# A change to a kernel

A Trainium2 kernel in raw Bass. Each change is traced through the code before it is run; then its result is given, and at the end why.

## The inputs

The reference program's inputs, by name, type and shape:

~~~text
x: float32 [32, 100, 128]
ctx_1024: float32 [32, 1444, 128]
mask_BxS2_bf1: bool [32, 1444]
g_xattn: float32 [2]
g_ffn: float32 [2]
L0_xattn_Wq1: float32 [128, 128]
L0_xattn_Wk1: float32 [128, 128]
L0_xattn_Wv1: float32 [128, 128]
L0_xattn_Wq2: float32 [128, 128]
L0_xattn_Wk2: float32 [128, 128]
L0_xattn_Wv2: float32 [128, 128]
L0_xattn_fc1_w: float32 [128, 128]
L0_xattn_fc1_b: float32 [128]
L0_xattn_fc2_w: float32 [128, 128]
L0_xattn_fc2_b: float32 [128]
L0_xattn_ln1_g: float32 [128]
L0_xattn_ln1_b: float32 [128]
L0_xattn_ln2_g: float32 [128]
L0_xattn_ln2_b: float32 [128]
L0_xattn_ln3_g: float32 [128]
L0_xattn_ln3_b: float32 [128]
L0_ffn_w_gate: float32 [512, 128]
L0_ffn_w_up: float32 [512, 128]
L0_ffn_w_down: float32 [128, 512]
L1_xattn_Wq: float32 [128, 128]
L1_xattn_bq: float32 [128]
L1_xattn_Wk: float32 [128, 128]
L1_xattn_bk: float32 [128]
L1_xattn_Wv: float32 [128, 128]
L1_xattn_bv: float32 [128]
L1_xattn_Wo: float32 [128, 128]
L1_xattn_bo: float32 [128]
L1_ffn_Wq: float32 [128, 128]
L1_ffn_bq: float32 [128]
L1_ffn_Wk: float32 [128, 128]
L1_ffn_bk: float32 [128]
L1_ffn_Wv: float32 [128, 128]
L1_ffn_bv: float32 [128]
L1_ffn_Wo: float32 [128, 128]
L1_ffn_bo: float32 [128]
L1_ffn_gW: float32 [128, 8]
L1_ffn_gb: float32 [8]
L1_ffn_W1: float32 [8, 128, 256]
L1_ffn_b1: float32 [8, 256]
L1_ffn_W2: float32 [8, 256, 128]
L1_ffn_b2: float32 [8, 128]
L1_ffn_ln1_g: float32 [128]
L1_ffn_ln1_b: float32 [128]
L1_ffn_ln2_g: float32 [128]
L1_ffn_ln2_b: float32 [128]
~~~

## The kernel

This version passes the check below. Parts that the changes do not touch are left out, as marked.

~~~python
from contextlib import ExitStack
import concourse.bass as bass
from concourse import mybir
F32 = mybir.dt.float32
F32R = mybir.dt.float32r
BF16 = mybir.dt.bfloat16
U8 = mybir.dt.uint8
U32 = mybir.dt.uint32
ALU = mybir.AluOpType
ACT = mybir.ActivationFunctionType
AX = mybir.AxisListType
D = 128
T = 100
S = 1444
BATCH = 32
GROUP = 4
GROUPS = BATCH // GROUP
TG = GROUP * T
HEADS, HD = 16, 8
HG = 4
HQ = HEADS * T
# ... lines 22 to 29 left out
INNER = 512
EXPERTS, FF = 8, 256
FT = EXPERTS * FF // D
EPS = 1e-5
DK_SCALE = float(HD) ** -0.5
# ... lines 35 to 46 left out
PAIRS = BATCH // PAIR
A_NORMS, A_TURNS, UNITS = 6, 5, BATCH // GROUP
C_NORMS, C_TURNS = 3, 3
B_LINKS = 11
WNAMES = ["q1T", "k1T", "q2T", "k2T", "v1", "v2", "fc1", "fc2", "xqT", "xkT", "xvT", "xo0", "xo1", "xo2", "xo3", "fq", "fk", "fv", "fo"]
# ... lines 52 to 69 left out
RING = (4, 5, 7)
Q_PARTS = ((0, 136), (136, 132), (268, 132))
Q_JOBS = 3 + HG
PHASES = 5
class Shared:
    pass
SIGNALS = """
att_free att_ready b_chain b_cleared consts_loaded ht_loaded kh_ready kl_ready m_turn_psum mx_ready nm_ready
ones_ready pen_ready0 pen_stored pt_ready pv_done q_ready qbd_ready qexp_ready quotient_ready rd_ready ring_drained
# ... lines 79 to 88 stand in the diff
f1_psum f1_ready f2_psum factors_ready gu_psum gu_used hout_ready inner_ready len1_psum len1_ready len2_ready
max2_ready pT_psum pT_ready quant_ready r2_psum rT2_ready rT_ready r_psum row_ready s1_psum s2_psum s2m_psum scaled1
scaled2 scaled3 sm1_ready v1_psum v1_ready y1_ready y2_ready y3_ready z1_psum z2T_psum z2T_ready z2_psum
""".split()
def build(nc, x, ctxn, ctxt, mask, wpack, cpack, rpack, kpack, w1, w2, b2, wgu, out):
    with ExitStack() as ctx:
        def sb(name, shape, dt=F32):
            return ctx.enter_context(nc.sbuf_tensor(name, shape, dt))
        def dram(name, shape):
            return nc.dram_tensor(name, shape, F32, kind="Internal").ap()
        def places(name, count):
            return [ctx.enter_context(nc.semaphore(f"{name}{p}")) for p in range(count)]
        t = Shared()
        t.sem = {n: ctx.enter_context(nc.semaphore(n)) for n in SIGNALS}
# ... lines 103 to 105 left out
        t.psum = ctx.enter_context(nc.psum_tensor("psum", [D, 8, 512], F32))
        pen_dram = dram("pen_scratch", [BATCH, S])
        x1 = dram("x1_scratch", [T, BATCH, D])
        h3t = dram("h3t_scratch", [D, BATCH * T])
        att = dram("att_scratch", [D, BATCH * PAIRED])
# ... lines 111 to 123 left out
        t.ident = t.K[:, K_ID:K_ID + D]
        t.mask16 = t.K[:, K_M16:K_M16 + HEADS]
# ... lines 126 to 131 left out
        def bank(b, rows=D, cols=512, at=0):
            return t.psum[0:rows, b, at:at + cols]
        def tok_bank(b):
            return t.psum[0:T, b, :].rearrange("p (j d) -> p j d", j=GROUP)
        def ts_(j, n=T):
            return slice(j * n, (j + 1) * n)
# ... lines 138 to 146 left out
        t.w, t.col, t.row, t.bank, t.tok_bank, t.ts_, t.linker = w, col, row, bank, tok_bank, ts_, linker
# ... lines 148 to 151 left out
def setup(nc, t, mask, wpack, cpack, rpack, kpack, b2, wgu, pen_dram):
    with ExitStack() as ctx:
        sem, wscale = t.sem, t.wscale
        WRAW = ctx.enter_context(nc.sbuf_tensor("WRAW", [D, 3 * INNER], F32))
        WTMP = ctx.enter_context(nc.sbuf_tensor("WTMP", [D, 3 * INNER], F32))
        MB = ctx.enter_context(nc.sbuf_tensor("MB0", [BATCH, S], U8))
        PEN = ctx.enter_context(nc.sbuf_tensor("PEN", [BATCH, S], F32))
        PENR = ctx.enter_context(nc.sbuf_tensor("PENR", [BATCH, S], F32R))
        any_key = ctx.enter_context(nc.sbuf_tensor("any_key", [BATCH, 1], F32))
# ... lines 161 to 174 left out
        def _(act):
# ... lines 176 to 180 left out
            for n in range(2):
                act.wait_ge(sem["m_turn_psum"], n + 1)
                nc.scalar.copy(t.M12[:, t.ts_(n, D)], t.bank(n, D, D))
        @block.tensor
        def _(pe):
            mm = nc.tensor.matmul
            pe.wait_ge(sem["consts_loaded"], 112)
            for n, (a, b) in enumerate((("q1T", "k1T"), ("q2T", "k2T"))):
                mm(t.bank(n, D, D), t.w(a), t.w(b), start=True, stop=True).then_inc(sem["m_turn_psum"], 1)
            pe.wait_ge(sem["wsum_ready"], 1)
            pe.wait_ge(sem["ones_ready"], 1)
            mm(t.bank(2, D, 3), t.ones[:, :], wscale[:, 0:3], start=True, stop=True).then_inc(sem["wsum_psum"], 1)
# ... lines 193 to 213 left out
def stage_a(nc, t, x, ctxn, ctxt, x1, h3t):
    with ExitStack() as ctx:
        def sb(name, shape, dt=F32):
            return ctx.enter_context(nc.sbuf_tensor("a_" + name, shape, dt))
        psum, K, wscale, tanhs, ident = t.psum, t.K, t.wscale, t.tanhs, t.ident
        w, col, row, bank, tok_bank = t.w, t.col, t.row, t.bank, t.tok_bank
# ... lines 220 to 222 left out
        sem = {n: nc.alloc_semaphore(name=n) for n in A_SIGNALS}
        ct_loaded, cn_loaded, x_loaded = places("a_ct_loaded", 3), places("a_cn_loaded", 3), places("a_x_loaded", UNITS)
        var, rstd_ready, shifted, normed = (places(n, A_NORMS) for n in ("a_var", "a_rstd", "a_shifted", "a_normed"))
        turned, tokT = places("a_turned", A_TURNS), places("a_tokT", A_TURNS)
        x1_stored, h3t_stored = places("x1_stored", 4), places("h3t_stored", 2)
        XIN = sb("XIN", [T, UNITS, GROUP, D])
        Y = sb("Y", [T, UNITS, GROUP, D])
        RT = sb("RT", [D, UNITS, TG])
        CT = sb("CT", [D, 3, SPAD])
        CN = sb("CN", [D, 3, KT, D])
        P = sb("P", [D, 2 * SPAD + 2 * KT * T])
# ... lines 234 to 242 left out
        AQ = sb("AQ", [T, 2, INNER])
        AQT = sb("AQT", [D, 2, TG], BF16)
# ... lines 245 to 251 left out
        rsum = sb("rsum", [T, BATCH])
# ... lines 253 to 262 left out
        PJ = P[0:T, 0:2 * SPAD].rearrange("p (m k) -> p m k", m=2)
        PTA = P[:, 2 * SPAD:].rearrange("p (m k t) -> p m k t", m=2, k=KT)
        RT1 = P[:, 0:2 * TG].rearrange("p (m c) -> p m c", m=2)
        VS = P[0:T, 2 * TG:2 * TG + 2 * INNER].rearrange("p (m j d) -> p m j d", m=2, j=GROUP)
# ... lines 267 to 274 left out
        def ticks(steps, count):
            for tick in range(count):
                for step, lag in steps:
                    if 0 <= tick - lag < UNITS:
                        step(tick - lag)
        @block.sync
        def _(sp):
# ... lines 282 to 286 left out
            for u in range(UNITS):
                sp.dma_start(XIN[:, u, :, :], x[:, u * GROUP:(u + 1) * GROUP, :]).then_inc(x_loaded[u], 16)
            sp.wait_ge(sem["a_cleared"], 1)
            for m in range(BATCH):
# ... lines 291 to 293 left out
            for u in range(UNITS + 1):
                if u < UNITS:
# ... lines 296 to 300 left out
            for place in range(4):
                sp.wait_ge(x1_stored[place], 16 * UNITS // 4)
            for place in range(2):
                sp.wait_ge(h3t_stored[place], 16 * UNITS // 2)
        @block.gpsimd
        def _(pool):
            pl = nc.gpsimd
            pl.memset(half[:, :], -0.5)
            pl.memset(CT[:, :, S:SPAD], 0.0)
            pl.memset(zeros[:, :, 3:4], 0.5)
            pl.tensor_tensor(bias2[:, :], t.R[:, RROW["ln2b"]:RROW["ln2b"] + D], t.R[:, RROW["fc2b"]:RROW["fc2b"] + D], ALU.add)
            pl.iota(key_pos[:, :], [[1, SPAD]], base=-SPAD, channel_multiplier=0,
                    allow_small_or_imprecise_dtypes=True).then_inc(sem["a_cleared"], 1)
            pool.wait_ge(sem["a_cleared"], 1)
            def rstd(k):
                def step(u):
                    pool.wait_ge(var[k], u + 1)
                    pl.tensor_tensor(rs[:, k, u % 2, :], ve[:, k, u % 2, :], half[:, :], ALU.pow).then_inc(rstd_ready[k], 1)
                return step
            def gain1(u):
                pool.wait_ge(normed[1], u + 1)
                pl.tensor_tensor(Y[:, u, :, :], Y[:, u, :, :], row("ln1g"), ALU.mult).then_inc(sem["scaled1"], 1)
                pool.wait_ge(sem["scaled1"], u + 1)
                pl.tensor_tensor(Y[:, u, :, :], Y[:, u, :, :], row("ln1b"), ALU.add).then_inc(sem["y1_ready"], 1)
            def gain2(u):
                p = u % 2
                pool.wait_ge(normed[2], u + 1)
                pl.tensor_tensor(Y2[:, p, :, :], Y2[:, p, :, :], row("ln2g"), ALU.mult).then_inc(sem["scaled2"], 1)
                pool.wait_ge(sem["scaled2"], u + 1)
                pl.tensor_tensor(YB[:, p, :, :], Y2[:, p, :, :], bias2[:, :].unsqueeze(1).to_broadcast([T, GROUP, D]), ALU.add)
                pl.tensor_tensor(Y2[:, p, :, :], Y2[:, p, :, :], row("ln2b"), ALU.add).then_inc(sem["y2_ready"], 1)
            def gain3(u):
                p = u % 2
                pool.wait_ge(normed[3], u + 1)
                pl.tensor_tensor(Y3[:, p, :, :], Y3[:, p, :, :], row("ln3g"), ALU.mult).then_inc(sem["scaled3"], 1)
                pool.wait_ge(sem["scaled3"], u + 1)
                pl.tensor_tensor(Y3[:, p, :, :], Y3[:, p, :, :], row("ln3b"), ALU.add).then_inc(sem["y3_ready"], 1)
            ticks(((rstd(0), 0), (gain1, 3), (rstd(1), 2)), UNITS + 3)
            ticks(((gain3, 1), (rstd(2), 0), (gain2, 0), (rstd(4), 1), (rstd(5), 3), (rstd(3), 0)), UNITS + 3)
        @block.scalar
        def _(act):
# ... lines 342 to 350 left out
            def turned0(u):
                act.wait_ge(turned[0], u + 1)
                nc.scalar.copy(HT[:, u % 2, :], bank(0, D, TG)).then_inc(tokT[0], 1)
            def turned1(u):
                act.wait_ge(turned[1], u + 1)
                nc.scalar.copy(HT2[:, u % 2, :], bank(7, D, TG)).then_inc(tokT[1], 1)
# ... lines 357 to 363 left out
            def rotated2(u):
                act.wait_ge(sem["r2_psum"], u + 1)
                nc.scalar.copy(RT[:, u, :], bank(7, D, TG)).then_inc(sem["rT2_ready"], 1)
            def rotated1(u):
                act.wait_ge(sem["r_psum"], u + 1)
                nc.scalar.copy(RT1[:, u % 2, :], bank(1, D, TG)).then_inc(sem["rT_ready"], 1)
                act.wait_ge(sem["v1_psum"], u + 1)
                nc.scalar.copy(VS[:, u % 2, :, :], tok_bank(2)).then_inc(sem["v1_ready"], 1)
            def weights1(u):
                act.wait_ge(sem["e1T_psum"], u + 1)
                nc.scalar.copy(E1T[:, u % 2, :], bank(5, T, TG)).then_inc(sem["e1T_ready"], 1)
# ... lines 375 to 389 left out
            def keep(m, r):
# ... lines 391 to 396 left out
                else:
                    nc.scalar.copy(PTA[:, m % 2, 8:11, :], bank(6, D, 3 * T).rearrange("p (k t) -> p k t", k=3))
                    nc.scalar.copy(PTA[0:REST, m % 2, 11, :], bank(6, REST, T, 3 * T)).then_inc(sem["pT_ready"], 1)
            cut_row(0)
            probabilities(0)
            for m in range(BATCH):
# ... lines 403 to 408 left out
                nc.scalar.copy(RT[:, m // GROUP, t.ts_(m % GROUP)], bank(7, D, T, TG)).then_inc(sem["z2T_ready"], 1)
                if m + 1 < BATCH:
                    probabilities(m + 1)
            def turned2(u):
                act.wait_ge(turned[2], u + 1)
                nc.scalar.copy(HT[:, u % 2, :], bank(0, D, TG)).then_inc(tokT[2], 1)
# ... lines 415 to 417 left out
            def turned3(u):
                act.wait_ge(turned[3], u + 1)
                nc.scalar.activation(HQT[:, u % 2, :], bank(0, D, TG), ACT.Copy, bias=-ROUND).then_inc(tokT[3], 1)
            def turned4(u):
# ... lines 422 to 424 left out
                nc.scalar.copy(HOUT[:, u % 2, :], bank(0, D, TG)).then_inc(sem["hout_ready"], 1)
# ... lines 426 to 457 left out
        def _(pe):
            mm = nc.tensor.matmul
# ... lines 460 to 463 left out
            def lengths(u):
                pe.wait_ge(sem["len1_ready"], u + 1)
                mm(bank(3 + u % 2, T, GROUP, TG), t.ones[0:1, 0:T], len1[:, u % 2, :], start=True, stop=True).then_inc(sem["len1_psum"], 1)
# ... lines 467 to 474 left out
            def project1(u):
                pe.wait_ge(tokT[0], u + 1)
                if u:
                    pe.wait_ge(sem["v1_ready"], u)
                mm(bank(1, D, TG), t.M12[:, 0:D], HT[:, u % 2, :], start=True, stop=True).then_inc(sem["r_psum"], 1)
# ... lines 480 to 482 left out
            def rotate2(u):
                pe.wait_ge(tokT[1], u + 1)
                mm(bank(7, D, TG), t.M12[:, D:2 * D], HT2[:, u % 2, :], start=True, stop=True).then_inc(sem["r2_psum"], 1)
# ... lines 486 to 509 left out
            def scores(m):
                u, j = divmod(m, GROUP)
                if m < 2:
                    pe.wait_ge(sem["rT2_ready"], UNITS)
# ... lines 514 to 525 left out
            def weigh(m, first, last):
                for k in range(first, last):
                    rows = D if k < KT - 1 else REST
                    x_ = mm(bank(7, D, T, TG), CN[0:rows, m % 3, k, :], PTA[0:rows, m % 2, k, :],
# ... lines 530 to 533 left out
            for m in range(BATCH):
# ... lines 535 to 537 left out
                for r in range(3):
# ... lines 539 to 542 left out
                    for k in range(4 * r, 4 * r + 4):
                        rows = D if k < KT - 1 else REST
                        x_ = nc.tensor.transpose(bank(6 + r % 2, rows, T, (k % 4) * T), PJ[:, m % 2, k * D:k * D + rows],
                                                 ident[0:T, 0:T])
                    x_.then_inc(sem["pT_psum"], 1)
# ... lines 548 to 561 left out
            def turn2(u):
# ... lines 563 to 565 left out
                elif u >= 2:
                    pe.wait_ge(tokT[3], u - 1)
                turn(0, Y2[:, u % 2], turned[2])
            def hidden(u):
                pe.wait_ge(tokT[2], u + 1)
                mm(bank(0, D, TG), w("fc1"), HT[:, u % 2, :], start=True, stop=True).then_inc(sem["f1_psum"], 1)
# ... lines 572 to 581 left out
            def turn4(u):
                pe.wait_ge(normed[5], u + 1)
                pe.wait_ge(tokT[3], min(u + 3, UNITS))
                turn(0, U5[:, u % 2], turned[4])
            def gate_up(j):
                def step(u):
                    m = u * GROUP + j
                    if j == 0:
                        pe.wait_ge(tokT[3], u + 1)
# ... lines 591 to 597 left out
            def down(j):
                def step(u):
# ... lines 600 to 603 left out
                    for c in range(4):
                        x_ = nc.tensor.transpose(bank(3, D, T, c * T), AQ[:, m % 2, c * D:(c + 1) * D], ident[0:T, 0:T])
                    x_.then_inc(sem["aqT_psum"], 1)
# ... lines 607 to 609 left out
                    for c in range(4):
                        x_ = mm(bank(2, T, D, j * D), AQT[:, m % 2, t.ts_(c)],
                                t.wq_int[:, 2 * INNER + c * D:2 * INNER + (c + 1) * D], start=(c == 0), stop=(c == 3))
                    x_.then_inc(sem["down_psum"], 1)
# ... lines 614 to 618 left out
            pe.wait_ge(sem["hout_ready"], UNITS)
# ... lines 620 to 773 left out
    after = not last or j + 2 < GROUP
# ... lines 775 to 798 left out
def stage_b(nc, t, ctxt, mask, pen_dram, h3t, att):
    with ExitStack() as ctx:
        def sb(name, shape, dt=F32):
            return ctx.enter_context(nc.sbuf_tensor("b_" + name, shape, dt))
        sem, psum, K, W, xbq = t.sem, t.psum, t.K, t.W, t.xbq
        w, col, bank, ts_ = t.w, t.col, t.bank, t.ts_
# ... lines 805 to 819 left out
        PT = sb("PT", [D, 2, HG, TG])
# ... lines 821 to 914 left out
        def _(pool):
            pl = nc.gpsimd
            pl.memset(part_max[:, :, :], 0.0)
            pl.memset(KS[:, :, :, S:].bitcast(F32), 0.0)
            pl.memset(mx[:, :], 0.0).then_inc(sem["b_cleared"], 1)
# ... lines 920 to 939 left out
            def low_keys(g, j):
# ... lines 941 to 944 left out
                pl.tensor_tensor(KL[:, :], KF[:, 0:S], KH[:, j % 2, :].bitcast(F32), ALU.subtract).then_inc(sem["kl_ready"], 1)
            def divide(g, j):
# ... lines 947 to 957 left out
                pl.tensor_tensor(both, both, bias, ALU.add).then_inc(sem["att_ready"], 1)
            pl.memset(V[:, :, 0:KT - 1, :, 16:32], 1.0)
            pl.memset(V[:, :, KT - 1, :, :], 0.0).then_inc(sem["v_cleared"], 1)
            pool.wait_ge(sem["v_cleared"], 1)
            pl.memset(V[0:REST, :, KT - 1, :, 16:32], 1.0).then_inc(sem["v_cleared"], 1)
# ... lines 963 to 967 left out
            pl.memset(KS[:, 1, :, 0:S].bitcast(F32), 1.0).then_inc(sem["b_cleared"], 1)
# ... lines 969 to 983 left out
        def _(act):
            def high_keys(at, ahead, g, j, c):
# ... lines 986 to 989 left out
                nc.scalar.copy(KH[:, j % 2, at_:at_ + size], KF[:, at_:at_ + size]).then_inc(sem["kh_ready"], 1)
            def value(at, ahead, g, j, i):
# ... lines 992 to 997 left out
                else:
                    nc.scalar.copy(rows_[:, 64:88, 0:16], bank(b, D, 3 * D).rearrange("p (g c) -> p g c", c=16))
                    nc.scalar.copy(rows_[0:REST, 88:96, 0:16],
                                   bank(b, REST, D, 3 * D).rearrange("p (g c) -> p g c", c=16)).then_inc(sem["v_drained"], 1)
            def gather(n):
                act.wait_ge(sem["pv_done"], n * KT)
                wait(act, sem["att_ready"], n - 1)
                nc.scalar.copy(OD[:, :], bank(6, D, PAIRED)).then_inc(sem["att_free"], 1)
            def exponent(n, kt, a):
# ... lines 1007 to 1009 left out
                nc.scalar.activation(PT[:, kt % 2, 2 * a:2 * a + 2, :], psum[:, 2 * a:2 * a + 2, 0:TG],
# ... lines 1011 to 1038 left out
            gather(BATCH)
        @block.tensor
        def _(pe):
            mm = nc.tensor.matmul
            pe.wait_ge(sem["b_cleared"], 2)
            def job(at, ahead, g, j, kind, i):
# ... lines 1045 to 1052 left out
                if kind == "query":
                    if i == 0:
                        pe.wait_ge(sem["ht_loaded"], (g + (j // GROUP + 1)) * 16)
                    if i < 3:
                        c, size = Q_PARTS[i]
                        m = mm(bank(b, D, size), w("xqT"), HT[:, c:c + size], start=True, stop=True)
                    else:
                        c = WSTACK + D * (i - 3)
                        m = mm(bank(b, D, TG), W[:, c:c + D], HT[:, :], start=True, stop=True)
                elif kind == "key":
# ... lines 1063 to 1065 left out
                    m = mm(bank(b, D, size), w("xkT"), CT[:, j % 2, c:c + size], start=True, stop=True)
                elif kind == "result":
                    wait(pe, sem["att_free"], n - 1)
                    pairs = OD[:, :].rearrange("p (b c t) -> p b c t", b=2, c=2)
                    for c in range(2):
                        m = mm(bank(b, D, PAIRED // 2).rearrange("p (b t) -> p b t", b=2),
                               K[:, K_SEL + c * D:K_SEL + (c + 1) * D], pairs[:, :, c, :], start=(c == 0), stop=(c == 1))
                elif kind == "value":
                    for k in range(4 * i, 4 * i + 4):
                        rows = D if k < KT - 1 else REST
                        m = mm(bank(b, rows, D, (k % 4) * D), CT[:, j % 2, k * D:k * D + rows], w("xvT"),
                               start=True, stop=True)
                elif kind == "max":
# ... lines 1079 to 1084 left out
                    if half is None:
                        m = mm(bank(b, 2 * LEFT, size), QBL[:, j % 2, :], KH[:, j % 2, at_:at_ + size], start=True, stop=True)
                    else:
                        rows = slice(ROW * half, ROW * half + ROW)
                        m = mm(bank(b, D, size), QBD[rows, j % 2, tile * D:(tile + 1) * D], KH[rows, j % 2, at_:at_ + size],
                               start=True, stop=True)
                else:
                    pe.wait_ge(sem["mx_ready"], n + 1)
                    m = nc.tensor.transpose(bank(b, QCH, D), mx[:, 0:QCH], t.ident)
                m.then_inc(sem["v_filled" if kind == "value" else "ring_filled"], 1)
            def score_piece(g, j, kt, p):
                n = g * GROUP + j
                half, a = divmod(p, 2)
# ... lines 1098 to 1104 left out
                for s in (2 * a, 2 * a + 1):
                    m = mm(bank(p, D, 2 * T, (s % 2) * 2 * T), KS[rows, j % 2, s, kt * D:(kt + 1) * D],
# ... lines 1107 to 1109 left out
            def weigh(g, j, kt):
# ... lines 1111 to 1115 left out
                for b in range(2):
                    for r in range(4):
                        m = mm(psum[32 * r:32 * r + 32, 6, b * 2 * T:(b + 1) * 2 * T], V[:, j % 2, kt, 4 * b + r, :],
                               PT[:, kt % 2, 2 * b + r // 2, (r % 2) * 2 * T:(r % 2 + 1) * 2 * T],
                               start=(kt == 0 and b == 0), stop=(kt == KT - 1), tile_position=(0, 32 * r),
                               skip_group_check=True)
# ... lines 1122 to 1148 left out
        def _(dve):
# ... lines 1150 to 1155 left out
            def drain(at, ahead, g, j, kind, i):
# ... lines 1157 to 1168 left out
                elif kind == "query":
# ... lines 1170 to 1181 left out
                elif kind == "key":
# ... lines 1183 to 1188 left out
                elif kind == "result":
# ... lines 1190 to 1193 left out
                elif kind == "max":
# ... lines 1195 to 1229 left out
def stage_c(nc, t, x1, att, w1, w2, out):
    with ExitStack() as ctx:
        def sb(name, shape, dt=F32):
            return ctx.enter_context(nc.sbuf_tensor("c_" + name, shape, dt))
        def places(name, count):
            return [ctx.enter_context(nc.semaphore(f"{name}{p}")) for p in range(count)]
        psum, K, tanhs, ident = t.psum, t.K, t.tanhs, t.ident
        w, col, row, bank, tok_bank = t.w, t.col, t.row, t.bank, t.tok_bank
        sem = {n: ctx.enter_context(nc.semaphore(n)) for n in C_SIGNALS}
        var, rstd_ready, shifted, normed = (places(n, C_NORMS) for n in ("c_var", "c_rstd", "c_shifted", "c_normed"))
        turned, tokT = places("c_turned", C_TURNS), places("c_tokT", C_TURNS)
        loaded, stored = places("c_loaded", 2), places("c_stored", 2)
        XIN = sb("XIN", [T, 2, GROUP, D])
        AIN = sb("AIN", [D, 2, GROUP, PAIRED])
        X = sb("X", [T, UNITS, GROUP, D])
        Y = sb("Y", [T, UNITS, GROUP, D])
        YT = sb("YT", [D, UNITS, TG])
        H = sb("H", [T, 3, GROUP, D])
        HT = sb("HT", [D, TG])
        OT = sb("OT", [D, TG])
# ... lines 1250 to 1258 stand in the diff
        OUT = sb("OUT", [T, 2, GROUP, D])
        HE = sb("HE", [D, 2, 2, TG])
        WT = sb("WT", [EXPERTS, 2, TG])
        W1 = sb("W1", [D, FT * D])
        W2 = sb("W2", [D, FT * D])
        rows = sb("rows", [T, 3, D])
        peak = sb("peak", [T, 2, 8])
        inv = sb("inv", [T, 2, HEADS])
        gt = sb("gt", [T, UNITS, 7, GROUP * EXPERTS])
# ... lines 1268 to 1275 left out
        LAST = UNITS - 1
        SLOTS = 2 * GROUP
        PIECES = UNITS * SLOTS
# ... lines 1279 to 1282 left out
        def _(sp):
# ... lines 1284 to 1289 left out
            sp.dma_start(W1[:, :], w1).then_inc(sem["big_loaded"], 16)
            sp.dma_start(W2[:, :], w2).then_inc(sem["big_loaded"], 16)
            for u in range(2, UNITS):
                sp.wait_ge(sem["attx_psum"], u - 1)
                sp.wait_ge(sem["x_ready"], u - 1)
                load(u)
            for u in range(UNITS):
                sp.wait_ge(sem["out_ready"], u + 1)
                sp.dma_start(out[:, u * GROUP:(u + 1) * GROUP, :], OUT[:, u % 2, :, :]).then_inc(stored[u % 2], 16)
            for place in range(2):
                sp.wait_ge(stored[place], 16 * UNITS // 2)
        @block.gpsimd
# ... lines 1302 to 1308 stand in the diff
                pl.tensor_tensor(rs[:, k, u % 2, :], ve[:, k, u % 2, :], half[:, :], ALU.pow).then_inc(rstd_ready[k], 1)
            def bias_in(u):
                pool.wait_ge(loaded[u % 2], 32 * (u // 2 + 1))
                pl.tensor_tensor(XIN[:, u % 2, :, :], XIN[:, u % 2, :, :], wide(0), ALU.add).then_inc(sem["xin_ready"], 1)
            def bias_middle(u):
                pool.wait_ge(turned[0], u + 1)
                pl.tensor_tensor(H[:, u % 3, :, :], H[:, u % 3, :, :], row("fbo"), ALU.add).then_inc(sem["hb_ready"], 1)
            def bias_out(u):
                pool.wait_ge(normed[0], u + 1)
                pl.tensor_tensor(X[:, u, :, :], X[:, u, :, :], wide(2), ALU.add).then_inc(sem["xb_ready"], 1)
            def spread(u):
                pool.wait_ge(sem["fk_ready"], u + 1)
                if u >= 2:
                    pool.wait_ge(sem["fs_psum"], (u - 1) * SLOTS)
                for j in range(GROUP):
                    pl.tensor_tensor(KBD[:, u % 2, j, :].rearrange("p (h k) -> p h k", h=4),
                                     FK[:, u % 2, t.ts_(j)].unsqueeze(1).to_broadcast([D, 4, T]),
                                     K[:, K_M4:K_M4 + 4].unsqueeze(2).to_broadcast([D, 4, T]), ALU.mult).then_inc(sem["kbd_ready"], 1)
            def gain(u):
                pool.wait_ge(normed[1], u + 1)
                pl.tensor_tensor(Y[:, u, :, :], Y[:, u, :, :], row("fln1g"), ALU.mult).then_inc(sem["y_scaled"], 1)
                pool.wait_ge(sem["y_scaled"], u + 1)
                pl.tensor_tensor(Y[:, u, :, :], Y[:, u, :, :], row("fln1b"), ALU.add).then_inc(sem["y_ready"], 1)
            def leave(u):
                pool.wait_ge(normed[2], u + 1)
                pl.tensor_tensor(OUT[:, u % 2, :, :], OUT[:, u % 2, :, :], wide(1), ALU.mult).then_inc(sem["out_scaled"], 1)
                pool.wait_ge(sem["out_scaled"], u + 1)
                pool.wait_ge(sem["xb_ready"], u + 1)
                pl.tensor_tensor(OUT[:, u % 2, :, :], OUT[:, u % 2, :, :], X[:, u, :, :], ALU.add).then_inc(sem["out_ready"], 1)
# ... lines 1338 to 1343 left out
            for b in range(UNITS):
                if b < LAST:
# ... lines 1346 to 1348 left out
                if b < LAST:
# ... lines 1350 to 1352 left out
                if b < LAST:
                    bias_middle(b + 1)
                    bias_out(b + 1)
                if b + 2 < UNITS:
                    bias_in(b + 2)
            rstd(1, LAST)
            gain(LAST)
            for u in range(UNITS):
# ... lines 1361 to 1363 left out
        def _(act):
# ... lines 1365 to 1371 left out
            def enter(u):
                if u >= 3:
                    act.wait_ge(sem["r_used"], u - 2)
                normalise(0, u, X[:, u], H[:, u % 3])
            def turned0(u):
                act.wait_ge(turned[0], u + 1)
                if u:
                    act.wait_ge(sem["fv_psum"], u)
                nc.scalar.copy(HT[:, :], bank(7, D, TG)).then_inc(tokT[0], 1)
            def keys(u):
                act.wait_ge(sem["fk_psum"], u + 1)
                if u >= 2:
                    act.wait_ge(sem["kbd_ready"], (u - 1) * GROUP)
                nc.scalar.activation(FK[:, u % 2, :], bank(7, D, TG), ACT.Identity, bias=col("fk")).then_inc(sem["fk_ready"], 1)
            def queries(u):
                act.wait_ge(sem["fq_psum"], u + 1)
                if u >= 2:
                    act.wait_ge(sem["fs_psum"], (u - 1) * SLOTS)
                nc.scalar.activation(FQ[:, u % 2, :], bank(7, D, TG), ACT.Identity, bias=t.xbq[:, 1:2],
                                     scale=DK_SCALE).then_inc(sem["fq_ready"], 1)
            def values(u):
                act.wait_ge(sem["fv_psum"], u + 1)
                if u >= 2:
                    act.wait_ge(sem["fo_psum"], (u - 1) * SLOTS)
                nc.scalar.copy(VS[:, u % 2, :, :, :].rearrange("p j a d -> p (j a) d")[:, :, 0:HD],
                               bank(7, T).rearrange("p (a d) -> p a d", d=HD)).then_inc(sem["fv_ready"], 1)
            def exponent(k):
                act.wait_ge(sem["sub_ready"], k + 1)
                nc.scalar.activation(P[:, k % 2, :], P[:, k % 2, :], ACT.Exp).then_inc(sem["fe_ready"], 1)
            def keep(k):
                act.wait_ge(sem["fpT_psum"], k + 1)
# ... lines 1403 to 1408 stand in the diff
            def middle(u):
                normalise(1, u, U2[:, u % 2], Y[:, u])
            def turned2(u):
                act.wait_ge(turned[2], u + 1)
                nc.scalar.copy(YT[:, u, :], bank(7, D, TG)).then_inc(tokT[2], 1)
            def gate_exponent(u):
                act.wait_ge(sem["gsub_ready"], u + 1)
                nc.scalar.activation(gt[:, u, 1, :], gt[:, u, 1, :], ACT.Exp).then_inc(sem["gexp_ready"], 1)
            def weights_turned(u):
                act.wait_ge(sem["wT_psum"], u + 1)
                if u >= 2:
                    act.wait_ge(sem["b2_psum"], u - 1)
                nc.scalar.copy(WT[:, u % 2, :], bank(7, EXPERTS, TG)).then_inc(sem["wT_ready"], 1)
            def rectify(n):
                u, e = divmod(n, EXPERTS)
                for f in range(2):
                    act.wait_ge(sem["moe_h_psum"], 2 * n + f + 1)
                    if f == 0 and n >= 2:
                        act.wait_ge(sem["moe_y_psum"], n - 1)
                    c = CB1 + 2 * e + f
                    nc.scalar.activation(HE[:, n % 2, f, :], bank((2 * n + f) % 4, D, TG), ACT.Relu,
                                         bias=t.C[:, c:c + 1]).then_inc(sem["moe_h_ready"], 1)
            def leave(u):
                if u >= 2:
                    act.wait_ge(stored[u % 2], 16 * (u // 2))
                normalise(2, u, U3[:, u % 2], OUT[:, u % 2])
            enter(0)
            turned0(0)
            keys(0)
            queries(0)
            values(0)
# ... lines 1440 to 1445 stand in the diff
                    middle(b - 1)
                keep(k)
                if k + 1 < PIECES:
                    exponent(k + 1)
                if s == 1 and b:
                    turned1(b - 1)
                if s == 1 and b >= 2:
                    gate_exponent(b - 2)
                if b < LAST:
                    if s == 3:
                        turned0(b + 1)
                    if s == 4:
                        keys(b + 1)
                    if s == 5:
                        queries(b + 1)
                    if s == 6:
# ... lines 1462 to 1467 stand in the diff
                rectify(n)
                if n == 0:
                    turned1(LAST)
                if n == 1:
                    gate_exponent(LAST - 1)
                if n == 6:
                    middle(LAST)
                if n == EXPERTS + 1:
                    turned2(LAST)
                if n == EXPERTS + 4:
                    gate_exponent(LAST)
                if e == 2 and u:
                    leave(u - 1)
                if e == 3 and u < LAST:
                    weights_turned(u + 1)
            leave(LAST)
        @block.tensor
        def _(pe):
            mm = nc.tensor.matmul
            def turn(src, signal):
                for j in range(GROUP):
                    last = nc.tensor.transpose(bank(7, D, T, j * T), src[:, j, :], ident[0:T, 0:T])
                last.then_inc(signal, 1)
            def project(b, lhsT, rhs, signal, width=D):
                for j in range(GROUP):
                    last = mm(bank(b, T, width, j * width), lhsT[:, t.ts_(j)], rhs, start=True, stop=True)
                last.then_inc(signal, 1)
            def attended(u):
# ... lines 1496 to 1501 stand in the diff
                    for c in range(4):
                        m = mm(bank(7, T, D, j * D), AIN[:, u % 2, j, t.ts_(c)], w(f"xo{c}"), start=(c == 0), stop=(c == 3))
                m.then_inc(sem["attx_psum"], 1)
            def turn0(u):
                pe.wait_ge(normed[0], u + 1)
                if u >= 2:
                    pe.wait_ge(sem["r_used"], u - 1)
# ... lines 1509 to 1520 stand in the diff
                u, j = divmod(m, GROUP)
                pe.wait_ge(sem["kbd_ready"], m + 1)
                pe.wait_ge(sem["fq_ready"], u + 1)
                if k >= 2:
                    pe.wait_ge(sem["sub_ready"], k - 1)
                for b in range(2):
                    r = 2 * c + b
                    dims = slice(32 * r, 32 * r + 32)
                    x_ = mm(bank(2 * (k % 2) + b, T, TG), FQ[dims, u % 2, t.ts_(j)], KBD[dims, u % 2, j, :],
                            start=True, stop=True, tile_position=(32 * r, 0))
                x_.then_inc(sem["fs_psum"], 1)
            def turn_pieces(k):
                pe.wait_ge(sem["fe_ready"], k + 1)
                if k:
                    pe.wait_ge(sem["fpT_ready"], k)
                for a in range(8):
                    x_ = nc.tensor.transpose(bank(4 + a // 4, T, T, (a % 4) * T), P[:, k % 2, t.ts_(a)], ident[0:T, 0:T])
                x_.then_inc(sem["fpT_psum"], 1)
            def weigh(k):
                m, c = divmod(k, 2)
                u, j = divmod(m, GROUP)
# ... lines 1542 to 1552 stand in the diff
                    pe.wait_ge(sem["x_ready"], u + 3)
                elif u < LAST:
                    pe.wait_ge(sem["gate_used"], u)
                else:
                    pe.wait_ge(sem["u_ready"], 1)
# ... lines 1558 to 1563 stand in the diff
                if u + 2 < UNITS:
                    pe.wait_ge(sem["fv_ready"], u + 3)
                elif u < LAST:
                    pe.wait_ge(sem["r_used"], u + 1)
                else:
                    pe.wait_ge(sem["u_ready"], 2)
# ... lines 1570 to 1575 stand in the diff
                if u == 0:
                    pe.wait_ge(sem["gate_used"], LAST)
                elif u == 1:
                    pe.wait_ge(sem["r_used"], UNITS)
                elif u == 2:
                    pe.wait_ge(sem["gate_used"], UNITS)
                else:
                    pe.wait_ge(sem["u_ready"], u)
                for j in range(GROUP):
                    x_ = nc.tensor.transpose(bank(7, EXPERTS, T, j * T), gt[:, u, 6, j * EXPERTS:(j + 1) * EXPERTS], ident[0:T, 0:T])
                x_.then_inc(sem["wT_psum"], 1)
            def bias(u):
                pe.wait_ge(sem["wT_ready"], u + 1)
                project(7, WT[:, u % 2], t.B2[:, :], sem["b2_psum"])
            def hidden(n):
                u, e = divmod(n, EXPERTS)
                if e == 0:
                    pe.wait_ge(tokT[2], u + 1)
                for f in range(2):
                    c = 2 * e + f
                    if n >= 2:
                        pe.wait_ge(sem["moe_h_ready"], 2 * n + f - 3)
                    mm(bank((2 * n + f) % 4, D, TG), W1[:, c * D:(c + 1) * D], YT[:, u, :],
                       start=True, stop=True).then_inc(sem["moe_h_psum"], 1)
            def expert(n):
                e = n % EXPERTS
                pe.wait_ge(sem["moe_h_ready"], 2 * n + 2)
                if n >= 2:
                    pe.wait_ge(sem["moe_y_used"], n - 1)
                for j in range(GROUP):
                    for f in range(2):
                        c = 2 * e + f
                        x_ = mm(bank(4 + n % 2, T, D, j * D), HE[:, n % 2, f, t.ts_(j)], W2[:, c * D:(c + 1) * D],
                                start=(f == 0), stop=(f == 1))
                x_.then_inc(sem["moe_y_psum"], 1)
            attended(0)
            turn0(0)
            keys(0)
            queries(0)
            values(0)
            scores(0)
            scores(1)
            for k in range(PIECES):
# ... lines 1619 to 1627 stand in the diff
                    if s == 3:
                        turn0(b + 1)
                    if s == 4:
                        keys(b + 1)
                    if s == 5:
                        queries(b + 1)
                    if s == 6:
                        values(b + 1)
                if b:
                    if s == 1:
                        turn1(b - 1)
                    if s == 2:
                        outer(b - 1)
                    if s == 7:
# ... lines 1642 to 1647 stand in the diff
            hidden(1)
            bias(0)
            for n in range(PIECES):
                u, e = divmod(n, EXPERTS)
                expert(n)
                if n + 2 < PIECES:
                    hidden(n + 2)
                if n == 0:
                    turn1(LAST)
                if n == 1:
                    outer(LAST)
                if n == EXPERTS + 1:
                    turn2(LAST)
                if n == EXPERTS + 2:
                    gate(LAST)
                if e == 3 and u < LAST:
                    turn_weights(u + 1)
                if e == 5 and u < LAST:
                    bias(u + 1)
        @block.vector
        def _(dve):
            v = nc.vector
            link, state = t.linker(dve, sem["c_chain"])
# ... lines 1671 to 1673 left out
            ts(rows[:, 2, :], t.R[:, RROW["fln2b"]:RROW["fln2b"] + D], tanhs[:, 3:4], None, ALU.mult).then_inc(sem["c_cleared"], 1)
# ... lines 1675 to 1688 left out
            def enter(u):
                dve.wait_ge(sem["attx_psum"], u + 1)
                dve.wait_ge(sem["xin_ready"], u + 1)
                v.scalar_tensor_tensor(out=X[:, u, :, :], in0=tok_bank(7), scalar=tanhs[:, 1:2], in1=XIN[:, u % 2, :, :],
                                       op0=ALU.mult, op1=ALU.add).then_inc(sem["x_ready"], 1)
                dve.wait_ge(sem["x_ready"], u + 1)
                moments(0, u, X[:, u])
            def subtract(k):
                p = k % 2
                dve.wait_ge(sem["fs_psum"], k + 1)
                sc = psum[0:T, 2 * p:2 * p + 2, 0:TG].rearrange("p b (h k) -> p b h k", h=4)
                link(v.tensor_reduce(peak[:, p, :], sc, AX.X, ALU.max))
                if k >= 2:
                    dve.wait_ge(sem["fpT_psum"], k - 1)
                for b in range(2):
                    last = v.tensor_tensor(P[:, p, b * TG:(b + 1) * TG].rearrange("p (h k) -> p h k", h=4), sc[:, b, :, :],
                                           peak[:, p, 4 * b:4 * b + 4].unsqueeze(2).to_broadcast([T, 4, T]), ALU.subtract)
# ... lines 1706 to 1716 stand in the diff
            def residual(u):
                dve.wait_ge(sem["wo_psum"], u + 1)
                dve.wait_ge(sem["hb_ready"], u + 1)
                if u >= 2:
                    dve.wait_ge(normed[1], u - 1)
                v.tensor_tensor(U2[:, u % 2, :, :], tok_bank(7), H[:, u % 3, :, :], ALU.add).then_inc(sem["r_used"], 1)
                dve.wait_ge(sem["r_used"], u + 1)
                moments(1, u, U2[:, u % 2])
# ... lines 1725 to 1727 left out
            def gate_first(u):
                dve.wait_ge(sem["gate_psum"], u + 1)
                v.tensor_tensor(ge(u, 0), bank(7, T, 32).rearrange("p (j e) -> p j e", j=GROUP),
                                t.R[:, RGB:RGB + EXPERTS].unsqueeze(1).to_broadcast(shape), ALU.add).then_inc(sem["gate_used"], 1)
                dve.wait_ge(sem["gate_used"], u + 1)
                link(v.tensor_reduce(sm[:, u % 2, 0, :], ge(u, 0), AX.X, ALU.max))
                v.tensor_tensor(ge(u, 1), ge(u, 0), sm[:, u % 2, 0, :].unsqueeze(2).to_broadcast(shape), ALU.subtract)\
                    .then_inc(sem["gsub_ready"], 1)
            def gate_top(u):
                dve.wait_ge(sem["gexp_ready"], u + 1)
# ... lines 1738 to 1749 left out
            def gate_weights(u):
# ... lines 1751 to 1757 left out
                v.tensor_tensor(gt[:, u, 6, :], gt[:, u, 2, :], gt[:, u, 5, :], ALU.add).then_inc(sem["w_ready"], 1)
            def first(u):
                dve.wait_ge(sem["b2_psum"], u + 1)
                if u >= 2:
                    dve.wait_ge(normed[2], u - 1)
                v.tensor_tensor(U3[:, u % 2, :, :], tok_bank(7), Y[:, u, :, :], ALU.add).then_inc(sem["u_ready"], 1)
                dve.wait_ge(sem["u_ready"], u + 1)
            def add(n):
                u, e = divmod(n, EXPERTS)
                dve.wait_ge(sem["moe_y_psum"], n + 1)
# ... lines 1768 to 1771 left out
                last.then_inc(sem["moe_y_used"], 1)
                dve.wait_ge(sem["moe_y_used"], n + 1)
# ... lines 1774 to 1776 left out
            for k in range(PIECES):
                b, s = divmod(k, SLOTS)
# ... lines 1779 to 1793 left out
                if b < LAST:
# ... lines 1795 to 1800 left out
            divide(BATCH - 1)
            gate_first(LAST - 1)
            for n in range(PIECES):
                u, e = divmod(n, EXPERTS)
# ... lines 1805 to 1807 left out
                if n == 2:
                    residual(LAST)
                if n == 3:
                    gate_top(LAST - 1)
                    gate_place(LAST - 1)
                    gate_weights(LAST - 1)
                if n == 4:
                    shift(1, LAST)
                if n == EXPERTS + 3:
                    gate_first(LAST)
                if n == EXPERTS + 5:
                    gate_top(LAST)
                    gate_place(LAST)
                    gate_weights(LAST)
# ... lines 1822 to 1825 left out
            shift(2, LAST)
def kernel(**inputs):
# ... lines 1828 to 1832 left out
    weights = {
# ... lines 1834 to 1836 left out
        "fq": a["L1_ffn_Wq"], "fk": a["L1_ffn_Wk"], "fv": a["L1_ffn_Wv"], "fo": a["L1_ffn_Wo"],
    }
    wo = a["L1_xattn_Wo"].T.reshape(2, 4, 2, HD, D)
    paired_bv = a["L1_xattn_bv"].reshape(2, 4, 2, HD)
    bv = np.zeros((2, 4, 4, HD), f)
    bv[:, :, 0:2] = paired_bv
    for b in range(2):
        for c in range(2):
            rows_ = np.zeros((4, 4, HD, D), f)
# ... lines 1846 to 1848 left out
    row_dims = np.concatenate([ROW * b + 2 * HD * (r % 4) + r // 4 for b in range(2)])
# ... lines 1850 to 1852 left out
    for s in range(PAIRS_ROW):
        stack, bias = np.zeros((D, D), f), np.zeros(D, f)
        for b in range(2):
            dims = slice(ROW * b + 2 * HD * s, ROW * b + 2 * HD * (s + 1))
# ... lines 1857 to 1874 left out
    kpack[:, K_M16:K_M16 + HEADS] = p[:, None] // HD == np.arange(HEADS)[None]
    head = row_dims // HD
# ... lines 1877 to 1879 left out
    kpack[:, K_M2:K_M2 + 2] = ((row % 4 < 3)[:, None] & (row[:, None] // 4 // HD == np.arange(2)[None])) | (row == PEN_ROW)[:, None]
# ... lines 1881 to 1883 left out
    for c in range(2):
        here = (p // HD % 4 == 1) if c else (p // HD % 4 != 1)
        kpack[:, K_SEL + c * D:K_SEL + (c + 1) * D] = (p[:, None] % 32 == 16) & (p[:, None] // 32 == p[None] // 32) & here[None]
    kpack[:, K_M4:K_M4 + 4] = p[:, None] // HD % 4 == np.arange(4)[None]
# ... lines 1888 to 1903 left out
    out = nc.dram_tensor("out_tokens", [T, BATCH, D], F32, kind="ExternalOutput").ap()
# ... lines 1905 to 1907 left out
~~~

## The check

Each version is built for the chip and then run in the instruction-level simulator with its race detector on. The run must end, and the outputs must be finite and agree with the reference within bounds. A version can fail by a data race, a semaphore race, a deadlock, NaN or inf, wrong values, a read of memory that it has not written, or a refusal by the build. The simulator fills memory that was never written with NaN and refuses most reads of bytes that still belong to an earlier tile.

## Change 1, to the kernel above

~~~diff
--- before.py
+++ after.py
@@ -79,10 +79,10 @@
 ring_filled setup_chain st_psum v_cleared v_drained v_filled wsum_psum wsum_ready
 """.split()
 C_SIGNALS = """
-attx_psum b2_psum big_loaded c_chain c_cleared fe_ready fk_psum fk_ready fo_psum fpT_psum fpT_ready fq_psum fq_ready
-fs_psum fu_ready fv_psum fv_ready gate_psum gate_used gexp_ready gsub_ready hb_ready kbd_ready moe_h_psum moe_h_ready
-moe_y_psum moe_y_used out_ready out_scaled r_used sub_ready u_ready wT_psum wT_ready w_ready wo_psum x_ready xb_ready
-xin_ready y_ready y_scaled
+attx_psum b2_psum back_psum big_loaded c_chain c_cleared fe_ready fk_psum fk_ready fo_psum fpT_psum fpT_ready fq_psum
+fq_ready fs_psum fu_ready fv_psum fv_ready gate_psum gate_used gexp_ready gsub_ready hb_ready kbd_ready moe_h_psum
+moe_h_ready moe_y_psum moe_y_used os_ready out_ready out_scaled r_used sub_ready u_ready wT_psum wT_ready w_ready
+wo_psum x_ready xb_ready xin_ready y_ready y_scaled
 """.split()
 A_SIGNALS = """
 a_chain a_cleared a_out_ready aqT_psum aqT_ready aq_ready down_psum e1T_psum e1T_ready e1_ready e2_ready eg_ready
@@ -1250,9 +1250,10 @@
         FQ = sb("FQ", [D, 2, TG])
         FK = sb("FK", [D, 2, TG])
         KBD = sb("KBD", [D, 2, GROUP, TG])
-        VS = sb("VS", [T, 2, GROUP, HEADS, HD + 1])
+        VS = sb("VS", [T, 2, GROUP, HEADS, 32])
         P = sb("P", [T, 2, HQ // 2])
         PT = sb("PT", [T, 2, 2, TG])
+        OS = sb("OS", [D, TG])
         U = sb("U", [T, 2, GROUP, D])
         U2 = sb("U2", [T, 2, GROUP, D])
         U3 = sb("U3", [T, 2, GROUP, D])
@@ -1302,7 +1303,7 @@
         def _(pool):
             pl = nc.gpsimd
             pl.memset(half[:, :], -0.5)
-            pl.memset(VS[:, :, :, :, HD:HD + 1], 1.0).then_inc(sem["c_cleared"], 1)
+            pl.memset(VS[:, :, :, :, HD:], 1.0).then_inc(sem["c_cleared"], 1)
             pool.wait_ge(sem["c_cleared"], 2)
             def rstd(k, u):
                 pool.wait_ge(var[k], u + 1)
@@ -1403,6 +1404,11 @@
                 if k >= 2:
                     act.wait_ge(sem["fo_psum"], k - 1)
                 nc.scalar.copy(PT[:, k % 2, :, :], psum[0:T, 4:6, 0:TG]).then_inc(sem["fpT_ready"], 1)
+            def outputs(m):
+                act.wait_ge(sem["fo_psum"], 2 * m + 2)
+                if m:
+                    act.wait_ge(sem["back_psum"], m)
+                nc.scalar.copy(OS[:, :], bank(6, D, TG)).then_inc(sem["os_ready"], 1)
             def turned1(u):
                 act.wait_ge(turned[1], u + 1)
                 nc.scalar.activation(OT[:, :], bank(7, D, TG), ACT.Identity, bias=col("fv")).then_inc(tokT[1], 1)
@@ -1440,6 +1446,8 @@
             exponent(0)
             for k in range(PIECES):
                 b, s = divmod(k, SLOTS)
+                if s % 2 == 0 and k:
+                    outputs(k // 2 - 1)
                 if s == 3 and b < LAST:
                     enter(b + 1)
                 if s == 5 and b:
@@ -1462,6 +1470,7 @@
                         values(b + 1)
                 if s == 7 and b:
                     turned2(b - 1)
+            outputs(BATCH - 1)
             weights_turned(0)
             for n in range(PIECES):
                 u, e = divmod(n, EXPERTS)
@@ -1496,6 +1505,7 @@
                 pe.wait_ge(loaded[u % 2], 32 * (u // 2 + 1))
                 if u:
                     pe.wait_ge(sem["fv_ready"], u)
+                    pe.wait_ge(sem["fu_ready"], (u - 1) * GROUP)
                 if u >= 3:
                     pe.wait_ge(sem["gate_used"], u - 2)
                 for j in range(GROUP):
@@ -1509,12 +1519,16 @@
                 turn(H[:, u % 3], turned[0])
             def keys(u):
                 pe.wait_ge(tokT[0], u + 1)
+                if u:
+                    pe.wait_ge(sem["fu_ready"], (u - 1) * GROUP + 2)
                 mm(bank(7, D, TG), w("fk"), HT[:, :], start=True, stop=True).then_inc(sem["fk_psum"], 1)
             def queries(u):
                 pe.wait_ge(sem["fk_ready"], u + 1)
                 mm(bank(7, D, TG), w("fq"), HT[:, :], start=True, stop=True).then_inc(sem["fq_psum"], 1)
             def values(u):
                 pe.wait_ge(sem["fq_ready"], u + 1)
+                if u:
+                    pe.wait_ge(sem["fu_ready"], (u - 1) * GROUP + 3)
                 project(7, HT, w("fv"), sem["fv_psum"])
             def scores(k):
                 m, c = divmod(k, 2)
@@ -1542,11 +1556,32 @@
                 pe.wait_ge(sem["fpT_ready"], k + 1)
                 pe.wait_ge(sem["fv_ready"], u + 1)
                 if m and not c:
-                    pe.wait_ge(sem["fu_ready"], m)
+                    pe.wait_ge(sem["os_ready"], m)
                 for a in range(8):
-                    x_ = mm(bank(6, T, HD + 1, (8 * c + a) * (HD + 1)), PT[:, k % 2, a // 4, t.ts_(a % 4)],
-                            VS[:, u % 2, j, 8 * c + a, :], start=True, stop=True)
+                    r, q = a % 4, 2 * c + a // 4
+                    x_ = mm(psum[32 * r:32 * r + 32, 6, q * T:(q + 1) * T], VS[:, u % 2, j, 8 * c + a, :],
+                            PT[:, k % 2, a // 4, t.ts_(r)], start=True, stop=True, tile_position=(0, 32 * r), skip_group_check=True)
                 x_.then_inc(sem["fo_psum"], 1)
+            def back(m):
+                u, j = divmod(m, GROUP)
+                pe.wait_ge(sem["os_ready"], m + 1)
+                if j == 0:
+                    if u < LAST:
+                        pe.wait_ge(sem["fk_ready"], u + 1)
+                    if u:
+                        pe.wait_ge(tokT[1], u)
+                if j == 1:
+                    if u < LAST:
+                        pe.wait_ge(tokT[0], u + 2)
+                    elif u:
+                        pe.wait_ge(sem["r_used"], u)
+                if j == 2:
+                    pe.wait_ge(sem["fq_ready"], min(u + 2, UNITS))
+                if j == 3 and u:
+                    pe.wait_ge(tokT[2], u)
+                for q in range(4):
+                    x_ = nc.tensor.transpose(bank(7, T, D, q * D), OS[:, t.ts_(q)], ident)
+                x_.then_inc(sem["back_psum"], 1)
             def turn1(u):
                 pe.wait_ge(sem["fu_ready"], (u + 1) * GROUP)
                 if u + 2 < UNITS:
@@ -1558,6 +1593,7 @@
                 turn(U[:, u % 2], turned[1])
             def outer(u):
                 pe.wait_ge(tokT[1], u + 1)
+                pe.wait_ge(sem["fu_ready"], min((u + 1) * GROUP + 1, BATCH))
                 project(7, OT, w("fo"), sem["wo_psum"])
             def turn2(u):
                 pe.wait_ge(sem["y_ready"], u + 1)
@@ -1570,6 +1606,7 @@
                 turn(Y[:, u], turned[2])
             def gate(u):
                 pe.wait_ge(tokT[2], u + 1)
+                pe.wait_ge(sem["fu_ready"], min((u + 2) * GROUP, BATCH))
                 project(7, YT[:, u], t.W[:, WGATE:WGATE + EXPERTS], sem["gate_psum"], EXPERTS)
             def turn_weights(u):
                 pe.wait_ge(sem["w_ready"], u + 1)
@@ -1619,9 +1656,11 @@
                 b, s = divmod(k, SLOTS)
                 if k + 2 < PIECES:
                     scores(k + 2)
+                if s % 2 == 0 and k:
+                    back(k // 2 - 1)
+                turn_pieces(k)
                 if s == 0 and b >= 2:
                     gate(b - 2)
-                turn_pieces(k)
                 if b < LAST:
                     if s == 0:
                         attended(b + 1)
@@ -1642,6 +1681,7 @@
                         turn2(b - 1)
                 weigh(k)
             pe.wait_ge(sem["big_loaded"], 32)
+            back(BATCH - 1)
             gate(LAST - 1)
             hidden(0)
             turn_weights(0)
@@ -1706,11 +1746,10 @@
                 last.then_inc(sem["sub_ready"], 1)
             def divide(m):
                 u, j = divmod(m, GROUP)
-                dve.wait_ge(sem["fo_psum"], 2 * m + 2)
+                dve.wait_ge(sem["back_psum"], m + 1)
                 if u >= 2:
                     dve.wait_ge(turned[1], u - 1)
-                width = HEADS * (HD + 1)
-                fo = bank(6, T, width).rearrange("p (h d) -> p h d", h=HEADS)
+                fo = bank(7, T).rearrange("p (h d) -> p h d", h=HEADS)
                 link(v.reciprocal(inv[:, m % 2, :], fo[:, :, HD]))
                 v.tensor_tensor(U[:, u % 2, j, :].rearrange("p (h d) -> p h d", h=HEADS), fo[:, :, 0:HD],
                                 inv[:, m % 2, :].unsqueeze(2).to_broadcast([T, HEADS, HD]), ALU.mult).then_inc(sem["fu_ready"], 1)
~~~

### Trace

1. Hunks, in order.
 - `C_SIGNALS`: adds `back_psum` and `os_ready`.
 - Buffers: `VS` inner width goes from 9 to 32 (4608 to 16384 bytes). New `OS` is [128, 400] fp32, 1600 bytes.
 - Pool: the memset of ones widens to `VS[..., HD:]`.
 - ACT: `outputs(m)` copies bank 6 to `OS`. It is called at even s and once after the loop.
 - PE waits: `attended`, `keys`, `values`, `outer` and `gate` gain `fu_ready` waits.
 - PE `weigh`: writes [32, T] blocks of bank 6, with `os_ready` replacing `fu_ready`.
 - PE `back(m)`: four transposes of `OS` into bank 7.
 - PE loop: `back` is placed before `turn_pieces`, and `gate` moves after it. `back(BATCH - 1)` follows the loop.
 - DVE `divide`: waits `back_psum` and reads bank 7.

2. Layout of `weigh`. Head h = 8c + a, r = a % 4, q = 2c + a//4, so h = 4q + r. For c=1, a=5: h=13, r=1, q=3, and 4·3+1=13. The stationary operand is [100, 32], the moving [100, 100], the output partitions 32r..32r+31 and columns 100q..100q+99, the last ending at 400 of 512. `tile_position=(0, 32 * r)` equals the output start partition. Each matmul is a complete group. `start=True` clears bits and not data in the bank × quadrant, so the neighbours' finished blocks stay.

3. Layout of `back`. `OS[:, 100q:100q+100]` is [128, 100], and its transpose is [100, 128] at column 128q, so element 32r+d lands at 128q+32r+d = 32h+d. `fo` splits 512 columns as 16×32, and `fo[:, :, HD]` is the ones-column sum. Numerically right.

4. Initialised bytes. The memset covers columns 8..31 and `values` writes 0..7, so all 32 are defined. The four `r` blocks for q=0..3 fill all 128 rows of 400 columns before `outputs` reads, since `fo_psum >= 2m+2` covers both pieces.

5. Bank 6 and `OS` reuse. `weigh(2m)` waits `os_ready >= m`, the copy of m-1. `outputs(m)` waits `back_psum >= m`, so `OS` is free. `PT` reuse still waits `fo_psum >= k-1`. Closed.

6. Space. Growth is 11776 + 1600 = 13376 bytes. The printed stage C buffers come to about 173 KB, and the shared tensors are partly left out, so the total cannot be formed.

7. In the block loop bank 7 is now shared by `back` and nine other users. PE order in block b:
 - s0: back(4b-1), gate(b-2), attended(b+1)
 - s1: turn1(b-1)
 - s2: back(4b), outer(b-1)
 - s3: turn0(b+1)
 - s4: back(4b+1), keys(b+1)
 - s5: queries(b+1)
 - s6: back(4b+2), values(b+1)
 - s7: turn2(b-1)
 Each write needs the previous content's reader to be finished. By the Trainium skill's PSUM page, a TensorE write beside a VectorE read of one bank × quadrant is a collision.

8. Middle block b=3.
 - gate(1) waits `fu_ready >= 12`, which is divide(11).
 - attended(4) waits `gate_used >= 2` and `fu_ready >= 12`.
 - turn1(2) waits `x_ready >= 5`, enter(4).
 - back(12) waits `tokT[1] >= 3`.
 - outer(2) waits `fu_ready >= 13`.
 - turn0(4) waits `r_used >= 3`.
 - back(13) waits `tokT[0] >= 5`.
 - keys(4) waits `fu_ready >= 14`.
 - back(14) waits `fq_ready >= 5`.
 - values(4) waits `fu_ready >= 15`.
 - turn2(2) waits `fv_ready >= 5`.
 - back(15) waits `tokT[2] >= 3`.
 All exact. The steady state holds.

9. First block, b=0. There is no turn1 at s1, so back(0) at s2 directly follows attended(1), whose reader is DVE `enter(1)`, signalling `x_ready` 2. Does back(0) wait for it? For j == 0, u = 0 it waits `os_ready >= 1` and `fk_ready >= 1`. The latter is keys(0), finished long before, so it orders nothing about enter(1). Indirect paths: scores(4), at k=2, waits `sub_ready >= 3`. `os_ready` 1 comes after ACT's exponent(2), which also needs subtract(2). Thus only DVE work up to subtract(2) is known done. Where `enter(1)` stands against subtract(2) is in lines 1795 to 1800, left out. ACT's enter at s == 3 and PE's attended at s == 0 allow a DVE place at s1, behind subtract(2), where back(0) may overwrite bank 7 while enter(1) reads it.

10. turn0(1) follows back(0), with no `fu_ready` wait. `normed[0] >= 2` needs DVE's shift of unit 1, which may follow divide(0) on that queue. The unseen loop decides.

11. Last block, b=7. There is no attended, turn0, keys, queries or values. back(29) at s4 waits `r_used >= 7`, which covers outer(6). back(30) at s6 follows back(29) directly, so divide(29) must be finished. It waits `fq_ready >= 8`, old, and `os_ready >= 31`. ACT issues outputs(30) after exponent(62), which needs subtract(62). In a DVE loop that takes one subtract per trip, divide(29) from trip 60 precedes that. Probably ordered.

12. turn2(6) at k=63 follows back(30), since values(8) does not exist. Its waits are `y_ready >= 7` and, by `elif u < LAST`, `r_used >= 7`. Neither involves divide(30). turn_pieces(63) needs `fe_ready >= 64`, hence subtract(63). If DVE trip 62 runs subtract(63) and then divide(30), the latter is still reading bank 7 (reciprocal, multiply) when turn2(6) may write it. No `fu_ready >= 31` is asked before that write. Only a divide placed ahead of subtract(63) would close it; lines 1779 to 1793 are left out.

13. Tail. back(31) waits `tokT[2] >= 7`, covering turn2(6). gate(6) waits `fu_ready >= 32`. turn_weights(0) waits `gate_used >= 7`. Closed.

14. Deadlock. At k=8b, outputs(4b-1) needs weigh(8b-1), earlier on PE; back follows, and divide needs back and, for u >= 2, a `turned[1]` count reached by a `turn1` earlier on PE. No cycle is visible.

15. Weighing. Arithmetic, layouts and the steady state hold. The edge blocks do not: back(0) after attended(1) carries a wait on an unrelated old signal, and turn2(6) after back(30) carries none for divide(30). Both rest on DVE order in unseen lines, yet two or three places would all have to fall favourably. The first met would be back(0) against enter(1) in bank 7. The forecast is a data race on PSUM bank 7; space is the smaller risk.

Verdict before the run: it fails with a data race (chance of passing: 27 in 100).

### Result

The version failed with a data race.

~~~text
PsumBankConflict: PSUM bank conflict (core 0): PE WRITE(psum) and the earlier DVE READ(psum) both use PSUM bank 7, partitions 0-31, and nothing orders them: the earlier instruction is DVE instruction #2804 and engine PE is only synchronized with DVE instructions through #2803.
Prior Instruction I-28666 : DVE TensorScalarPtr wait:S[xin_ready]>=2 out=[dt.float32@c_X_set+512:[[4096, 100], [1, 512]]] in=[dt.float32@psum_set+3584:[[4096, 100], [1, 512]], dt.float32@tanhs_set+1:[[4, 100], [1, 1]], dt.float32@c_XIN_set+512:[[1024, 100], [1, 512]]] op0=AluOpType.mult reverse0=False op1=AluOpType.add reverse1=False apply_transpose=False is_tensor_scalar_addr=False is_scalar_tensor_tensor=True is_tensor_tensor_scan=False negate_second_output=False  update:S[x_ready]++1
Current Instruction I-25448 :  PE Matmult wait:S[fk_ready]>=1 out=[dt.float32@psum_set+3584:[[4096, 100], [1, 128]]] in=[dt.float32@K_set:[[525, 128], [1, 128]], dt.float32@c_OS_set:[[400, 128], [1, 100]]] start_tensor_calc=True stop_tensor_calc=True is_transpose=True tile_size=(128, 128) tile_position=(0, 0) 
~~~

## Trying a fix

Step 9 found this. The prior instruction, DVE #2804 waiting `xin_ready` >= 2, is `enter(1)` reading bank 7; the current PE transpose from `c_OS_set`, waiting `fk_ready` >= 1, is `back(0)`. PE knows DVE only through #2803. Steps 10, 11 and 12 name neighbouring places that rest on left-out DVE order; these are given waits too.

~~~diff
--- before.py
+++ after.py
@@ -1515,4 +1515,6 @@
             def turn0(u):
                 pe.wait_ge(normed[0], u + 1)
+                if u:
+                    pe.wait_ge(sem["fu_ready"], (u - 1) * GROUP + 1)
                 if u >= 2:
                     pe.wait_ge(sem["r_used"], u - 1)
@@ -1566,7 +1568,9 @@
                 u, j = divmod(m, GROUP)
                 pe.wait_ge(sem["os_ready"], m + 1)
+                if m:
+                    pe.wait_ge(sem["fu_ready"], m)
                 if j == 0:
                     if u < LAST:
-                        pe.wait_ge(sem["fk_ready"], u + 1)
+                        pe.wait_ge(sem["x_ready"], u + 2)
                     if u:
                         pe.wait_ge(tokT[1], u)
@@ -1598,4 +1602,5 @@
             def turn2(u):
                 pe.wait_ge(sem["y_ready"], u + 1)
+                pe.wait_ge(sem["fu_ready"], min((u + 1) * GROUP + 3, BATCH))
                 if u + 2 < UNITS:
                     pe.wait_ge(sem["fv_ready"], u + 3)
~~~

`back(0)` now waits for `enter(1)`, `turn0(1)` for `divide(0)`, `back(30)` for `divide(29)` and `turn2(6)` for `divide(30)`. The new `fu_ready` counts were already demanded no later on PE by the old `weigh`, and `enter(1)` is the next DVE instruction after those PE knew, so the added waits should not deadlock. The change's own waits in `attended` and `outer` still rest on left-out DVE order, which is the remaining risk. The build already fitted the space. Chance of passing: 85 in 100.

The patched version passed the check.

The pass confirms that waiting for `enter(1)` cures the reported race; the patched version was not run on a chip. The patch keeps the whole change but for the old `fk_ready` wait. The three `fu_ready` hunks state each needed reader directly, and no run tested them alone: in middle blocks the waits of `turn1`, `outer`, `keys` and `values` already give that order. One count was not the old `weigh`'s: it stopped at 31, and the 32 that `turn2(7)` now waits for is already waited for by `turn1(7)`, earlier on PE.

## Why change 1 failed

The rule is the PSUM page's: a TensorE write and a VectorE read of one bank and quadrant must be ordered. In the kernel before the change, `divide` read bank 6, and the next bank 7 writer after `attended(1)` was `turn0(1)`, whose `normed[0]` count follows from `enter(1)`.

A run on the chip could go wrong: for such a collision the page reports wrong read data and error 1004, and an early transpose would also overwrite the attended result.

The trace in hindsight. Step 9 decided it: its `sub_ready` count recounts correctly, since scores(4) waits for 3, so subtract(2) is done. Placing `enter(1)` behind subtract(2) was a guess about left-out DVE lines; the message agrees with it.

Steps 10, 11 and 12 also rest on left-out DVE order. The patched version adds a wait at each, so its pass does not tell whether those places were faults. The first run settled space, since that version was built and simulated. The trace did not check `back(3)`, which is issued at trip 8, the first of block 1, and follows `values(1)` with no direct wait on `fv_ready` >= 2. Its `os_ready` >= 4 comes from an ACT copy issued after ACT's own `values(1)`, which orders it, and the patched version leaves it so.

To carry over. When a new writer joins a shared PSUM bank in a software-pipelined loop, list the bank's previous content and reader for each trip, the first block included, and check that a wait, or a chain of waits, is met only after that reader has finished. A count that was reached earlier orders nothing about it.
